# Edge-kernel setup and main loop: deeper gather ring for the node-boundary search, paced zero-fill of the scatter target, reordered ScalarE split copies

A Trainium2 kernel in raw Bass, reviewed for correctness before it was run.

## The reference

~~~python
import numpy as np
import jax
import jax.numpy as jnp
def _softmax(x, axis=-1):
    return jax.nn.softmax(x, axis=axis)
def _gelu(x):
    return jax.nn.gelu(x, approximate=True)
def _silu(x):
    return jax.nn.silu(x)
def _sigmoid(x):
    return jax.nn.sigmoid(x)
def _layernorm(x, axis=-1, eps=1e-05):
    m = jnp.mean(x, axis=axis, keepdims=True)
    v = jnp.var(x, axis=axis, keepdims=True)
    return (x - m) / jnp.sqrt(v + eps)
def _scatter_add(tgt, idx, src, axis=0):
    return tgt.at[idx].add(src)
def _segment_sum(src, seg, n):
    return jax.ops.segment_sum(src, seg, n)
kernel_name = 'mk_gnn_resnorm_d2_gnn_r8_5201cb'
def setup_inputs(seed: int=0):
    np.random.seed(seed)
    _w = jnp.asarray
    def _rec_inputs():
        import jax
        import jax.numpy as jnp
        _gk = jax.random.key(seed)
        x = -0.0009044 + 1 * jax.random.normal(jax.random.fold_in(_gk, 1), (12500, 32), jnp.float32)
        src = jax.random.randint(jax.random.fold_in(_gk, 2), (200000,), 0, 12500, jnp.int32)
        dst = jnp.minimum((12500 * jax.random.uniform(jax.random.fold_in(_gk, 3), (200000,)) ** 2.0).astype(jnp.int32), 99999)
        _o = jnp.argsort(dst, stable=True)
        src = src[_o]
        dst = dst[_o]
        edge_attr_10 = jax.random.uniform(jax.random.fold_in(_gk, 12), (200000, 10), jnp.float32, 0.0, 1)
        edge_attr_3 = 0.00109039 + 0.999626 * jax.random.normal(jax.random.fold_in(_gk, 13), (200000, 3), jnp.float32)
        edge_weight = jax.random.uniform(jax.random.fold_in(_gk, 14), (200000,), jnp.float32, 0.0, 0.999997)
        return (x, src, dst, edge_attr_10, edge_attr_3, edge_weight)
    x, src, dst, edge_attr_10, edge_attr_3, edge_weight = _rec_inputs()
    def _L0_gnn_setup():
        import jax, jax.numpy as jnp
        import numpy as np
        MUL = 16
        MOUT = 8
        TANH_GAIN = 1.593
        INV_SQRT3 = 0.5773502691896258
        PW_S = 0.17677669529663687
        PW_V = 0.25
        def _w3j_121():
            s2, s6 = (2 ** 0.5, 6 ** 0.5)
            M = np.zeros((5, 3, 3))
            M[0, 0, 1] = M[0, 1, 0] = 1 / s2
            M[1, 1, 2] = M[1, 2, 1] = 1 / s2
            M[2] = np.diag([-1.0, -1.0, 2.0]) / s6
            M[3, 0, 2] = M[3, 2, 0] = 1 / s2
            M[4] = np.diag([1.0, -1.0, 0.0]) / s2
            return jnp.asarray(np.transpose(M, (1, 0, 2)) / 5 ** 0.5, jnp.float32)
        W3J121 = _w3j_121()
        def _sph(edge_vec):
            n = edge_vec / jnp.linalg.norm(edge_vec, axis=1, keepdims=True)
            x, y, z = (n[:, 0], n[:, 1], n[:, 2])
            y1 = 3.0 ** 0.5 * n
            s15 = 15.0 ** 0.5
            y2 = jnp.stack([s15 * x * y, s15 * y * z, 5.0 ** 0.5 / 2 * (3 * z * z - 1), s15 * x * z, s15 / 2 * (x * x - y * y)], axis=1)
            return (y1, y2)
        def _forward(x, edge_src, edge_dst, edge_vec, emb, norm, W1, W2):
            N, E = (x.shape[0], edge_src.shape[0])
            xs = jnp.concatenate([x[edge_src, :8], x[edge_dst, :8]], axis=1)
            xv = jnp.concatenate([x[edge_src, 8:].reshape(E, 8, 3), x[edge_dst, 8:].reshape(E, 8, 3)], axis=1)
            y1, y2 = _sph(edge_vec)
            h = 2.0 ** 0.5 * jax.nn.relu(emb @ W1 / 10.0 ** 0.5)
            w = (h @ W2 / 16.0 ** 0.5).reshape(E, 7, MUL, MOUT)
            wa_s, wb_s, wa_g, wb_g, wc, wd, we = [w[:, i] for i in range(7)]
            s_out = PW_S * (jnp.einsum('eu,euw->ew', xs, wa_s) + INV_SQRT3 * jnp.einsum('eui,ei,euw->ew', xv, y1, wb_s))
            g_out = PW_S * (jnp.einsum('eu,euw->ew', xs, wa_g) + INV_SQRT3 * jnp.einsum('eui,ei,euw->ew', xv, y1, wb_g))
            v_out = PW_V * (INV_SQRT3 * jnp.einsum('eu,ek,euw->ewk', xs, y1, wc) + INV_SQRT3 * jnp.einsum('eui,euw->ewi', xv, wd) + jnp.einsum('eui,ea,iak,euw->ewk', xv, y2, W3J121, we))
            s_act = TANH_GAIN * jnp.tanh(s_out)
            gates = TANH_GAIN * jnp.tanh(g_out)
            edge_ftr = jnp.concatenate([s_act, (gates[:, :, None] * v_out).reshape(E, 24)], axis=1) * norm[:, None]
            return jax.ops.segment_sum(edge_ftr, edge_dst, num_segments=N)
        key = jax.random.key(seed)
        ks = jax.random.split(key, 8)
        N, E = (6250, 37500)
        return {'x': jax.random.normal(ks[0], (N, 32), jnp.float32), 'edge_src': jax.random.randint(ks[1], (E,), 0, N), 'edge_dst': jax.random.randint(ks[2], (E,), 0, N), 'edge_vec': jax.random.normal(ks[3], (E, 3), jnp.float32), 'emb': jax.random.uniform(ks[4], (E, 10), jnp.float32), 'norm': jax.random.uniform(ks[5], (E,), jnp.float32), 'W1': jax.random.normal(ks[6], (10, 16), jnp.float32), 'W2': jax.random.normal(ks[7], (16, 896), jnp.float32)}
    _L0_gnn_all = _L0_gnn_setup()
    _L0_gnn_in = {k: v for k, v in _L0_gnn_all.items() if k in ('W1', 'W2')}
    del _L0_gnn_all
    def _L1_gnn_setup():
        import jax, jax.numpy as jnp
        import numpy as np
        N_NODES = 12500
        N_EDGES = 200000
        DIM1 = 32
        LEAKY_SLOPE = 0.01
        key = jax.random.key(seed)
        k1, k2, k3, k4 = jax.random.split(key, 4)
        h = jax.random.normal(k1, (N_NODES, DIM1), dtype=jnp.float32)
        attn_w = jax.random.normal(k2, (2 * DIM1,), dtype=jnp.float32) * (1.0 / np.sqrt(2 * DIM1))
        src = jax.random.randint(k3, (N_EDGES,), 0, N_NODES, dtype=jnp.int32)
        dst = jax.random.randint(k4, (N_EDGES,), 0, N_NODES, dtype=jnp.int32)
        return {'h': h, 'attn_w': attn_w, 'src': src, 'dst': dst}
    _L1_gnn_all = _L1_gnn_setup()
    _L1_gnn_in = {k: v for k, v in _L1_gnn_all.items() if k in ('attn_w',)}
    del _L1_gnn_all
    return {'x': x, 'src': src, 'dst': dst, 'edge_attr_10': edge_attr_10, 'edge_attr_3': edge_attr_3, 'edge_weight': edge_weight, 'L0_gnn_W1': _L0_gnn_in['W1'], 'L0_gnn_W2': _L0_gnn_in['W2'], 'L1_gnn_attn_w': _L1_gnn_in['attn_w']}
def reference(x, src, dst, edge_attr_10, edge_attr_3, edge_weight, L0_gnn_W1, L0_gnn_W2, L1_gnn_attn_w):
    import jax
    import jax.numpy as jnp
    def _L0_gnn_ref(x, edge_src, edge_dst, edge_vec, emb, norm, W1, W2):
        import jax, jax.numpy as jnp
        import numpy as np
        MUL = 16
        MOUT = 8
        TANH_GAIN = 1.593
        INV_SQRT3 = 0.5773502691896258
        PW_S = 0.17677669529663687
        PW_V = 0.25
        def _w3j_121():
            s2, s6 = (2 ** 0.5, 6 ** 0.5)
            M = np.zeros((5, 3, 3))
            M[0, 0, 1] = M[0, 1, 0] = 1 / s2
            M[1, 1, 2] = M[1, 2, 1] = 1 / s2
            M[2] = np.diag([-1.0, -1.0, 2.0]) / s6
            M[3, 0, 2] = M[3, 2, 0] = 1 / s2
            M[4] = np.diag([1.0, -1.0, 0.0]) / s2
            return jnp.asarray(np.transpose(M, (1, 0, 2)) / 5 ** 0.5, jnp.float32)
        W3J121 = _w3j_121()
        def _sph(edge_vec):
            n = edge_vec / jnp.linalg.norm(edge_vec, axis=1, keepdims=True)
            x, y, z = (n[:, 0], n[:, 1], n[:, 2])
            y1 = 3.0 ** 0.5 * n
            s15 = 15.0 ** 0.5
            y2 = jnp.stack([s15 * x * y, s15 * y * z, 5.0 ** 0.5 / 2 * (3 * z * z - 1), s15 * x * z, s15 / 2 * (x * x - y * y)], axis=1)
            return (y1, y2)
        def _forward(x, edge_src, edge_dst, edge_vec, emb, norm, W1, W2):
            N, E = (x.shape[0], edge_src.shape[0])
            xs = jnp.concatenate([x[edge_src, :8], x[edge_dst, :8]], axis=1)
            xv = jnp.concatenate([x[edge_src, 8:].reshape(E, 8, 3), x[edge_dst, 8:].reshape(E, 8, 3)], axis=1)
            y1, y2 = _sph(edge_vec)
            h = 2.0 ** 0.5 * jax.nn.relu(emb @ W1 / 10.0 ** 0.5)
            w = (h @ W2 / 16.0 ** 0.5).reshape(E, 7, MUL, MOUT)
            wa_s, wb_s, wa_g, wb_g, wc, wd, we = [w[:, i] for i in range(7)]
            s_out = PW_S * (jnp.einsum('eu,euw->ew', xs, wa_s) + INV_SQRT3 * jnp.einsum('eui,ei,euw->ew', xv, y1, wb_s))
            g_out = PW_S * (jnp.einsum('eu,euw->ew', xs, wa_g) + INV_SQRT3 * jnp.einsum('eui,ei,euw->ew', xv, y1, wb_g))
            v_out = PW_V * (INV_SQRT3 * jnp.einsum('eu,ek,euw->ewk', xs, y1, wc) + INV_SQRT3 * jnp.einsum('eui,euw->ewi', xv, wd) + jnp.einsum('eui,ea,iak,euw->ewk', xv, y2, W3J121, we))
            s_act = TANH_GAIN * jnp.tanh(s_out)
            gates = TANH_GAIN * jnp.tanh(g_out)
            edge_ftr = jnp.concatenate([s_act, (gates[:, :, None] * v_out).reshape(E, 24)], axis=1) * norm[:, None]
            return jax.ops.segment_sum(edge_ftr, edge_dst, num_segments=N)
        return _forward(x, edge_src, edge_dst, edge_vec, emb, norm, W1, W2)
    def _L1_gnn_ref(h, attn_w, src, dst):
        import jax, jax.numpy as jnp
        import numpy as np
        N_NODES = 12500
        N_EDGES = 200000
        DIM1 = 32
        LEAKY_SLOPE = 0.01
        N, d = h.shape
        s_src = h @ attn_w[:d]
        s_dst = h @ attn_w[d:]
        e = s_src[src] + s_dst[dst]
        e = jnp.where(e >= 0, e, LEAKY_SLOPE * e)
        m = jax.ops.segment_max(e, dst, num_segments=N)
        ex = jnp.exp(e - m[dst])
        denom = jax.ops.segment_sum(ex, dst, num_segments=N)
        alpha = ex / denom[dst]
        out = jax.ops.segment_sum(h[src] * alpha[:, None], dst, num_segments=N)
        return out
    x = _layernorm(x + _L0_gnn_ref(x, src, dst, edge_attr_3, edge_attr_10, edge_weight, L0_gnn_W1, L0_gnn_W2), axis=-1)
    x = _layernorm(x + _L1_gnn_ref(x, L1_gnn_attn_w, src, dst), axis=-1)
    return x
_drawn_inputs = setup_inputs
def setup_inputs(seed=0):
    import zlib
    import numpy as np
    out = dict(_drawn_inputs(seed))
    spreads = {}
    factors = {}
    for name, (base, spread) in spreads.items():
        noise = np.random.default_rng([zlib.crc32(name.encode()), seed]).standard_normal(out[name].shape)
        drawn = base * np.exp(spread * noise) if base else spread * noise
        out[name] = jnp.asarray(drawn.astype(out[name].dtype))
    for name, factor in factors.items():
        out[name] = (out[name] * factor).astype(out[name].dtype)
    return out
~~~

## The kernel before

This version passed the check below.

Parts that the change does not touch are left out, as marked.

~~~python
import concourse.bass as bass
from concourse import mybir
from contextlib import ExitStack
def gnn_resnorm_kernel(nc, x, src, dst, emb, vec, weight, W1, W2, attn, out):
    f32 = mybir.dt.float32
    f32r = mybir.dt.float32r
    i32 = mybir.dt.int32
    ALU = mybir.AluOpType
    ACT = mybir.ActivationFunctionType
    AX = mybir.AxisListType
    N, DIM = x.shape
    E = src.shape[0]
    NEMB, HID = W1.shape
    P = 125
    EP = E // P
    NP = N // P
    assert P * EP == E and P * NP == N
    C = 40
    PAIRS = EP // (2 * C)
    GT = 4
    GW = GT * P
    GC = C // GT
    G2 = 2 * GC
    MO = 8
    NOUT = 6 * MO
    KF = 32
    NT = 3
    QF = 80
    FD = QF + NEMB
    FW = NT * KF
    HJ = HID // 2
    SB = 400
    EARLY = 60
    NSB = E // SB
    ZROW = E + 200
    PAD = 256
    R1 = DIM + 2
    BIG = 3.0e38
    EPS = 1e-5
    TG = 1.593
    PW_S, PW_V, INV3 = 0.17677669529663687, 0.25, 0.5773502691896258
    KS = PW_S / HID ** 0.5
    KV = PW_V / HID ** 0.5
    C121 = 1.5 ** 0.5
    def edges(ap, width):
        return ap.rearrange("(p c) f -> p c f", c=EP) if width > 1 else ap.rearrange("(p c) -> p c", c=EP)
    ctx = ExitStack()
    with ctx:
        def sb(name, shape, dt=f32):
            return ctx.enter_context(nc.sbuf_tensor(name, shape, dt))
        def sem(name):
            return ctx.enter_context(nc.semaphore(name))
        def dram(name, shape, dt=f32):
            return nc.dram_tensor(name, shape, dt, kind="Internal").ap()
# ... lines 55 to 57 left out
        xd_d = dram("xd_d", (E, DIM))
        sd_d = dram("sd_d", (E, 1))
        dir_d = dram("dir_d", (E, 3))
        keep_d = dram("keep_d", (E,))
# ... lines 62 to 86 left out
        G_ps = [ctx.enter_context(nc.psum_tensor(f"G_ps{i}", [128, 1024], f32)) for i in range(2)]
        T_ps = ctx.enter_context(nc.psum_tensor("T_ps", [128, 512], f32))
        H_ps = ctx.enter_context(nc.psum_tensor("H_ps", [128, 512], f32))
        R_ps = ctx.enter_context(nc.psum_tensor("R_ps", [128, 512], f32))
        Y_ps = ctx.enter_context(nc.psum_tensor("Y_ps", [128, 512], f32))
# ... lines 92 to 98 left out
        with ExitStack() as st:
            def sbt(name, shape, dt=f32):
                return st.enter_context(nc.sbuf_tensor(name, shape, dt))
            dst_i = sbt("dst_i", [P, EP], i32)
            dstf = sbt("dstf", [P, EP + 1])
            prev_i = sbt("prev_i", [P, 1], i32)
            keep = sbt("keep", [P, EP])
            dirv = sbt("dirv", [P, EP * 3])
            sq = sbt("sq", [P, EP * 3])
            s2 = sbt("s2", [P, EP])
            rn = sbt("rn", [P, EP])
            samp_b = sbt("samp_b", [P, NSB])
            samp_i = sbt("samp_i", [P, NSB], i32)
            node_i = sbt("node_i", [P, NP], i32)
            nodef = sbt("nodef", [P, NP])
            NF = 4
            JW = max(SB, NSB)
            junk = sbt("junk", [P, NF * JW], mybir.dt.bfloat16)
            cnt = sbt("cnt", [P, NP])
            blk_i = sbt("blk_i", [P, NP], i32)
            fine = sbt("fine", [P, NP])
            blkbuf = sbt("blkbuf", [P, NF * SB])
            w2s = sbt("w2s", [HID, 7 * 128])
            zeros = sbt("zeros", [P, 3200])
            w2x = sbt("w2x", [HID, NOUT * KF])
            w2d = sbt("w2d", [HID, NOUT * 4 * KF])
            w_hi = sbt("w_hi", [128, NOUT * HID], f32r)
            w1x = sbt("w1x", [128, 2 * 128])
            w1_hi = sbt("w1_hi", [128, 2 * 128], f32r)
            wr = sbt("wr", [HID, 128])
            head_row = sbt("head_row", [P, P])
# ... lines 130 to 136 left out
            with nc.Block() as block:
                @block.sync
                def _(sp):
# ... lines 140 to 146 left out
                        sp.dma_start(idx[h][:, :], edges(src, 1)[:, h * C:(h + 1) * C]).then_inc(S(f"b_idx{h}"), 16)
                    sp.dma_start(dirv[:, :], vec.rearrange("(p c) f -> p (c f)", c=EP)).then_inc(S("a_vec"), 16)
                    sp.dma_start(xn[:, :], x.rearrange("(p k) f -> p (k f)", k=NP)).then_inc(S("a_x"), 16)
                    sp.dma_start(w2s[:, :], W2).then_inc(S("a_w"), 16)
                    sp.dma_start(attn_b[:, :], attn.rearrange("(a f) -> a f", a=1).broadcast_to([P, 2 * DIM])).then_inc(S("a_w"), 16)
                    sp.wait_ge(S("a_wh0"), 1)
                    for i in range(4):
                        row = KF * i + QF - 2 * KF
                        for half in range(2):
                            sp.dma_start(w1x[row:row + NEMB, half * 128:(half + 1) * 128].rearrange("k (w j) -> k w j", j=HJ),
                                         W1[:, half * HJ:(half + 1) * HJ].rearrange("k (w j) -> k w j", w=1).broadcast_to([NEMB, 2 * MO, HJ])).then_inc(S("a_w1"), 16)
                    sp.wait_ge(S("a_dstf"), 1)
                    sp.dma_start(dstf_d.rearrange("a b -> (a b)").rearrange("(p c) -> p c", c=EP), dstf[:, 1:]).then_inc(S("a_dstd"), 16)
                    sp.wait_ge(S("a_zero"), 1)
                    for i in range(EP * DIM // 3200):
                        sp.dma_start(xd_d.rearrange("(p c) f -> p (c f)", c=EP)[:, i * 3200:(i + 1) * 3200], zeros[:, :]).then_inc(S("a_xd0"), 16)
                    sp.dma_start(sd_d.rearrange("(p c) a -> p (c a)", c=EP), zeros[:, 0:EP]).then_inc(S("a_xd0"), 16)
                    sp.dma_start(y0_d[E:E + PAD, :].rearrange("(a b) f -> a (b f)", a=64), zeros[0:64, 0:4 * DIM]).then_inc(S("a_pad"), 16)
                    sp.dma_start(y1_d[E:E + PAD, :].rearrange("(a b) f -> a (b f)", a=64), zeros[0:64, 0:4 * R1]).then_inc(S("a_pad"), 16)
                    sp.dma_start(end_d[0:1, :], zeros[0:1, 0:1]).then_inc(S("a_end"), 16)
                    sp.wait_ge(S("a_endf"), 1)
                    sp.dma_start(end_d[1:N + 1, :].rearrange("(p k) a -> p (k a)", k=NP), endf[:, :]).then_inc(S("a_end"), 16)
                    sp.wait_ge(S("a_end"), 32)
                    sp.dma_start(startf[:, :], end_d[0:N, :].rearrange("(p k) a -> p (k a)", k=NP)).then_inc(S("a_start"), 16)
                    sp.wait_ge(S("a_keep"), 1)
                    sp.dma_start(keep_d.rearrange("(p c) -> p c", c=EP), keep[:, :]).then_inc(S("a_out"), 16)
                    sp.wait_ge(S("a_dir"), 1)
                    sp.dma_start(dir_d.rearrange("(p c) f -> p (c f)", c=EP), dirv[:, :]).then_inc(S("a_out"), 16)
                    sp.wait_ge(S("a_out"), 32)
                    sp.wait_ge(S("a_pad"), 32)
                @block.gpsimd
                def _(pool):
                    nc.gpsimd.memset(prev_i[:, :], -1).then_inc(S("a_prev0"), 1)
                    nc.gpsimd.memset(ones[:, :], 1.0).then_inc(S("a_ones"), 1)
                    nc.gpsimd.memset(ident[:, :], 0.0).then_inc(S("a_id"), 1)
                    pool.wait_ge(S("a_id"), 1)
                    nc.gpsimd.affine_select(out=ident[:, :], in_=ident[:, :], compare_op=ALU.not_equal, fill=1.0, base=0,
                                            pattern=[[-1, 128]], channel_multiplier=1).then_inc(S("a_id"), 1)
                    nc.gpsimd.iota(node_i[:, :], [[1, NP]], base=0, channel_multiplier=NP).then_inc(S("a_iota"), 1)
                    nc.gpsimd.iota(part_i[:, :], [[0, 1]], base=0, channel_multiplier=1).then_inc(S("a_iota"), 1)
                    nc.gpsimd.memset(red[:, :], 0.0).then_inc(S("a_red"), 1)
                    pool.wait_ge(S("a_red"), 1)
                    nc.gpsimd.memset(w1x[:, :], 0.0).then_inc(S("a_wh0"), 1)
                    for i, (b, o0, nw, r0) in enumerate(((0, 0, 2 * MO, 0), (1, 3 * MO, 2 * MO, 0), (2, 2 * MO, MO, 0), (2, 5 * MO, MO, 64))):
                        blk = red[:, b * NOUT + o0:b * NOUT + o0 + nw]
# ... lines 192 to 199 left out
                    def early(i):
                        h, c = divmod(i, C)
                        if c == 0:
                            pool.wait_ge(S(f"b_idx{h}"), 16)
                        nc.gpsimd.indirect_dma_start(out=gx[h][:, c * DIM:(c + 1) * DIM], out_offset=None, in_=x,
                                                     in_offset=bass.IndirectOffsetOnAxis(idx[h][:, c:c + 1], 0)).then_inc(S(f"b_gx{h}"), 16)
                    for i in range(EARLY):
# ... lines 207 to 209 left out
                    for k in range(NP):
                        if k >= NF:
                            pool.wait_ge(S("a_fine"), k - NF + 1)
                        nc.gpsimd.indirect_dma_start(out=blkbuf[:, (k % NF) * SB:(k % NF + 1) * SB], out_offset=None, in_=dstf_d,
                                                     in_offset=bass.IndirectOffsetOnAxis(blk_i[:, k:k + 1], 0)).then_inc(S(f"a_fg{k % NF}"), 16)
                    pool.wait_ge(S("a_start"), 16)
                    nc.gpsimd.indirect_dma_start(out=endh[:, :], out_offset=None, in_=end_d,
                                                 in_offset=bass.IndirectOffsetOnAxis(idx1[:, :], 0)).then_inc(S("a_endh"), 16)
                    nc.gpsimd.indirect_dma_start(out=hx_keep[:, :], out_offset=None, in_=x,
                                                 in_offset=bass.IndirectOffsetOnAxis(head_i[:, :], 0)).then_inc(S("a_hx"), 16)
                    pool.wait_ge(S("a_link0"), 2)
                    nc.gpsimd.affine_select(out=link[:, :], in_=link[:, :], compare_op=ALU.is_gt, fill=0.0, base=0,
                                            pattern=[[1, P]], channel_multiplier=-1).then_inc(S("a_link"), 1)
                    pool.wait_ge(S("a_idx"), 1)
                    pool.wait_ge(S("a_x"), 16)
                    pool.wait_ge(S("a_xd0"), 16 * (EP * DIM // 3200 + 1))
                    for k in range(NP):
                        nc.gpsimd.indirect_dma_start(out=xd_d, out_offset=bass.IndirectOffsetOnAxis(first_i[:, k:k + 1], 0),
                                                     in_=xn[:, k * DIM:(k + 1) * DIM], in_offset=None,
                                                     bounds_check=E - 1, oob_is_err=False).then_inc(S("a_xd"), 16)
                    pool.wait_ge(S("a_xd"), 16 * NP)
                    pool.wait_ge(S("a_hx"), 16)
                    pool.wait_ge(S("a_link"), 1)
                @block.vector
                def _(dve):
                    n = [0]
                    def step(ins):
                        n[0] += 1
                        ins.then_inc(S("a_dve"), 1)
                        dve.wait_ge(S("a_dve"), n[0])
                    V = nc.vector
                    V.memset(zeros[:, :], 0.0).then_inc(S("a_zero"), 1)
                    dve.wait_ge(S("a_dst"), 16)
                    V.tensor_copy(dstf[:, 1:], dst_i[:, :]).then_inc(S("a_dstf"), 1)
# ... lines 244 to 249 left out
                    V.tensor_copy(head_i[:, :], dst_i[:, 0:1])
                    step(V.tensor_scalar(idx1[:, :], dstf[:, 1:2], 1.0, None, ALU.add))
                    V.memset(w2x[:, :], 0.0).then_inc(S("a_head"), 1)
                    dve.wait_ge(S("a_iota"), 2)
                    V.tensor_copy(partf[:, :], part_i[:, :])
                    step(V.tensor_copy(nodef[:, :], node_i[:, :]))
                    dve.wait_ge(S("a_id"), 2)
                    step(V.tensor_scalar(diag[:, :], ident[0:P, 0:P], headf[:, :], None, ALU.mult))
                    V.memset(t1[:, 0:1], 0.0).then_inc(S("a_diag"), 1)
                    dve.wait_ge(S("a_hrow"), 1)
                    V.tensor_scalar(link[:, :], R_ps[0:P, 0:P], tailf[:, :], None, ALU.is_equal).then_inc(S("a_link0"), 2)
                    dve.wait_ge(S("a_sampb"), 16)
                    step(V.tensor_copy(samp_b[:, :], samp_i[:, :]))
                    for k in range(NP):
                        if k >= NF:
                            dve.wait_ge(S("a_coarse"), k - NF + 1)
                        V.tensor_scalar(junk[:, (k % NF) * JW:(k % NF) * JW + NSB], samp_b[:, :], nodef[:, k:k + 1], None, ALU.is_le, ALU.add,
                                        accum_out=cnt[:, k:k + 1]).then_inc(S("a_coarse"), 1)
                    dve.wait_ge(S("a_coarse"), NP)
                    step(V.tensor_scalar(tn[:, 0:NP], cnt[:, :], -1.0, 0.0, ALU.add, ALU.max))
                    V.tensor_copy(blk_i[:, :], tn[:, 0:NP]).then_inc(S("a_blk"), 1)
                    for k in range(NP):
                        dve.wait_ge(S(f"a_fg{k % NF}"), 16 * (k // NF + 1))
                        if k >= NF:
                            dve.wait_ge(S("a_fine"), k - NF + 1)
                        V.tensor_scalar(junk[:, (k % NF) * JW:(k % NF) * JW + SB], blkbuf[:, (k % NF) * SB:(k % NF + 1) * SB], nodef[:, k:k + 1], None,
                                        ALU.is_le, ALU.add, accum_out=fine[:, k:k + 1]).then_inc(S("a_fine"), 1)
                    dve.wait_ge(S("a_fine"), NP)
                    V.scalar_tensor_tensor(endf[:, :], tn[:, 0:NP], float(SB), fine[:, :], ALU.mult, ALU.add).then_inc(S("a_endf"), 1)
                    dve.wait_ge(S("a_endf"), 1)
# ... lines 280 to 292 left out
                    for o, f0, i, k in ((0, 0, 0, KS), (0, 16, 1, KS * INV3 * 3.0 ** 0.5), (1, 0, 2, KS),
                                        (1, 16, 3, KS * INV3 * 3.0 ** 0.5), (4, 0, 4, KV * INV3 * 3.0 ** 0.5), (4, 16, 6, KV * C121)):
                        V.tensor_scalar(w2o[:, o, :, f0:f0 + 16], w2v[:, i], k, None, ALU.mult).then_inc(S("a_w2x"), 1)
                    for o, f0 in ((2, 0), (3, 16), (5, 0)):
                        V.tensor_copy(w2o[:, o, :, f0:f0 + 16], wrv).then_inc(S("a_w2x"), 1)
# ... lines 298 to 301 left out
                    step(V.tensor_tensor(sq[:, :], dirv[:, :], dirv[:, :], ALU.mult))
                    V.tensor_reduce(s2[:, :], sq[:, :].rearrange("p (c a) -> p c a", a=3), AX.X, ALU.add).then_inc(S("a_s2"), 1)
                    dve.wait_ge(S("a_sqrt"), 1)
                    step(V.reciprocal(rn[:, :], s2[:, :]))
# ... lines 306 to 355 left out
        with ExitStack() as st:
            def sbt(name, shape, dt=f32):
                return st.enter_context(nc.sbuf_tensor(name, shape, dt))
# ... lines 359 to 369 left out
            F = two("F", C1 * FW)
            PCG = 2
            PCW = PCG * GT
            HL = [sbt(f"HL{h}", [P, PCW * 4 * FW], f32r) for h in range(2)]
            O = two("O", C1 * DIM)
            Z = two("Z", C1 * DIM)
            zr = sbt("zr", [P, C * DIM])
            tmp = sbt("tmp", [P, C * 48])
            FT = [sbt(f"FT{k}", [128, NT * GW], f32r) for k in range(2)]
# ... lines 379 to 397 left out
            NPC = 4
            PCF = DIM // NPC
            assert PCF == MO
            SP = GC // PCG
            AHEAD = 4
            NG = PAIRS * G2
            NCH = 2 * PAIRS
            with nc.Block() as block:
# ... lines 406 to 493 left out
                def _(act):
                    A = nc.scalar
                    HSCALE = (2.0 / NEMB) ** 0.5
                    def spread(ch, h, t):
                        act.wait_ge(S(f"b_ld{h}"), t * 64 + 64)
                        if some(ch):
                            act.wait_ge(S("b_fs"), ch * NPC)
                        xvv = xv[h][:, :].rearrange("p (c f) -> p f c", f=DIM)
                        xtv = xt[:, :].rearrange("p (f c) -> p f c", c=C1)[:, :, 1:]
                        A.activation(xtv[:, 0:8], xvv[:, 0:8], ACT.Copy).then_inc(S("b_sp"), 1)
                        A.activation(xtv[:, 8:DIM].rearrange("p (a u) c -> p a u c", a=3), xvv[:, 8:DIM].rearrange("p (u a) c -> p a u c", a=3), ACT.Copy).then_inc(S("b_sp"), 1)
                    def gather_sums(ch, h, t):
                        act.wait_ge(S(f"b_z{h}"), t * NPC + NPC)
                        if some(ch):
                            act.wait_ge(S("b_st"), ch * 16)
                        A.activation(zr[:, :].rearrange("p (c f) -> p c f", f=DIM), Z[h][:, :].rearrange("p (f c) -> p c f", c=C1)[:, 1:], ACT.Copy).then_inc(S("b_zr"), 1)
                    def copy_rows(i, ch, h, t):
                        g = gx[h][:, :].rearrange("p (c f) -> p c f", f=DIM)
                        if i == 0:
                            act.wait_ge(S(f"b_gx{h}"), t * 16 * C + 16 * C)
                            if not isinstance(ch, int) or ch > 1:
                                act.wait_ge(S("b_lo"), ch * SP - SP)
                            A.activation(Fv[h][:, :, 0:8], g[:, :, 0:8], ACT.Copy).then_inc(S("b_fa"), 1)
                        if i == 1:
                            A.activation(Fv[h][:, :, 32:80].rearrange("p c (a u) -> p c a u", a=3)[:, :, :, 0:8],
                                         g[:, :, 8:32].rearrange("p c (u a) -> p c a u", a=3), ACT.Copy).then_inc(S("b_fa"), 1)
                        if i == 2:
                            act.wait_ge(S(f"b_ld{h}"), t * 64 + 64)
                            A.activation(Fv[h][:, :, QF:FD], em[h][:, :].rearrange("p (c f) -> p c f", f=NEMB), ACT.Copy).then_inc(S("b_fa"), 1)
                    def high(pc, q, ch, h, r):
                        if q == 0 and r == 0:
                            act.wait_ge(S("b_d"), ch * 3 + 3)
                            act.wait_ge(S("b_fa"), ch * 3 + 3)
                        if r == 0 and (not isinstance(pc, int) or pc > 1):
                            act.wait_ge(S("b_T"), (pc * PCG - PCG) * NT)
                        A.activation(HLp[(h * SP + q) % 2][:, :, :, r, 0, :], Fv[h][:, q * PCW:(q + 1) * PCW].rearrange("p c (t f) -> p c t f", f=KF),
                                     ACT.Copy).then_inc(S("b_hi"), 1)
                    def low_again(pc, q, h):
                        act.wait_ge(S("b_lo"), pc + 1)
                        v = HLv[(h * SP + q) % 2]
                        A.activation(v[:, :, 1, 1, :], v[:, :, 0, 1, :].bitcast(f32), ACT.Copy).then_inc(S("b_lo2"), 1)
                    def out_of_T(n, k, i):
                        act.wait_ge(S("b_T"), n * NT + i + 1)
                        if i == 0 and (not isinstance(n, int) or n > 1):
                            act.wait_ge(S("b_G"), n * 3 - 3)
                        A.activation(FT[k][:, i * GW:(i + 1) * GW], T_ps[:, 0:GW], ACT.Copy).then_inc(S("b_FT"), 1)
                    def relu(n, k, i):
                        act.wait_ge(S("b_H"), n * 2 + i + 1)
                        if i == 0 and (not isinstance(n, int) or n > 1):
                            act.wait_ge(S("b_mul"), n * 3 - 3)
                        A.activation(hid[k][:, i * GW:(i + 1) * GW], H_ps[:, 0:GW], ACT.Relu, scale=HSCALE).then_inc(S("b_hid"), 1)
                    def out_of_R(n, k):
                        act.wait_ge(S("b_R"), n + 1)
                        if not isinstance(n, int) or n > 1:
                            act.wait_ge(S("b_Y"), n - 1)
                        A.activation(rt[k][:, :], R_ps[0:NOUT, 0:GW], ACT.Copy).then_inc(S("b_rt"), 1)
                    def tanh(m):
                        act.wait_ge(S("b_Y"), m * 2 + 2)
                        if some(m):
                            act.wait_ge(S("b_gs"), m * 2)
                        A.activation(th[:, :].rearrange("p (c f) -> p c f", f=16),
                                     Y_ps[0:P, 0:W2G * NOUT].rearrange("p (c f) -> p c f", f=NOUT)[:, :, 0:16], ACT.Tanh).then_inc(S("b_th"), 1)
                    def turn(t, first=False, last=False):
                        for g in range(G2):
                            n, k, gc, h = t * G2 + g, g % 2, g % GC, g // GC
                            more1 = not (last and g == G2 - 1)
                            more2 = not (last and g >= G2 - 2)
                            if g % 2 == 0 and not (first and g < 4):
                                tanh(t * GC + (g - 4) // 2)
                            pt = (g + AHEAD) // PCG
                            split, sh, sq = t * 2 * SP + pt, pt // SP % 2, pt % SP
                            if more1:
                                relu(n + 1, 1 - k, 0)
                            if more2:
                                out_of_T(n + 2, k, 0)
                            if g % 2 == 0 and not (last and g + AHEAD >= G2):
                                high(split, sq, t * 2 + pt // SP, sh, 0)
                            if more1:
                                relu(n + 1, 1 - k, 1)
                            if more2:
                                out_of_T(n + 2, k, 1)
                            if g % 2 == 0 and not (last and g + AHEAD >= G2):
                                high(split, sq, t * 2 + pt // SP, sh, 1)
                            if g % 2 == 1 and not (last and g - 1 + AHEAD >= G2):
                                low_again(split, sq, sh)
                            if more2:
                                out_of_T(n + 2, k, 2)
                            if not (first and g == 0):
                                out_of_R(n - 1, 1 - k)
                            if gc == 0:
                                if not (last and h == 1):
                                    spread(t * 2 + h + 1, 1 - h, t + h)
                                if not first:
                                    gather_sums(t * 2 + h - 2, h, t - 1)
                            if not (last and h == 1) and 0 < gc < 4:
                                copy_rows(gc - 1, t * 2 + h + 1, 1 - h, t + h)
                    act.wait_ge(S("b_init"), 9)
                    spread(0, 0, 0)
                    for i in range(3):
                        copy_rows(i, 0, 0, 0)
                    for i in range(2):
                        high(i, i, 0, 0, 0)
                        high(i, i, 0, 0, 1)
                        low_again(i, i, 0)
                    for n in range(2):
# ... lines 599 to 612 left out
                def _(pe):
                    Tn = nc.tensor
                    def transposes(n, g, pc, i):
                        if i == 0 and g % PCG == 0:
                            pe.wait_ge(S("b_lo2"), pc + 1)
                        if some(n) or i > 0:
                            pe.wait_ge(S("b_FT"), n * NT + i)
                        for c in range(GT):
# ... lines 621 to 706 left out
                def _(dve):
                    V = nc.vector
                    def carry_x(ch, h):
                        if some(ch):
                            dve.wait_ge(S("b_fs"), ch * NPC)
                        a = xt[:, :].rearrange("p (f c) -> p f c", c=C1)[:, :, 0]
                        V.tensor_copy(a[:, 0:8], Fv[1 - h][:, C - 1, 8:16]).then_inc(S("b_cx"), 1)
                        V.tensor_copy(a[:, 8:DIM].rearrange("p (a u) -> p a u", a=3),
                                      Fv[1 - h][:, C - 1, 32:80].rearrange("p (a u) -> p a u", a=3)[:, :, 8:16]).then_inc(S("b_cx"), 1)
                    def fill(i, ch, h, t):
                        if i == 0:
# ... lines 718 to 720 left out
                            if not isinstance(ch, int) or ch > 1:
                                dve.wait_ge(S("b_lo"), ch * SP - SP)
                                dve.wait_ge(S("b_hi"), ch * 2 * SP - 2 * SP)
                        f0 = 8 if i == 0 else 32 + 16 * (i - 1) + 8
                        V.tensor_tensor_scan(out=F[h][:, f0 * C1:(f0 + 8) * C1], data0=kp[h][:, :], data1=xt[:, i * 8 * C1:(i + 1) * 8 * C1],
                                             initial=0.0, op0=ALU.mult, op1=ALU.add).then_inc(S("b_fs"), 1)
                    def along(ch, h):
                        dve.wait_ge(S("b_fs"), ch * NPC + NPC)
                        dve.wait_ge(S("b_fa"), ch * 3 + 2)
                        if some(ch):
# ... lines 731 to 733 left out
                    def low(pc, q, h):
                        dve.wait_ge(S("b_hi"), pc * 2 + 2)
                        v = HLp[(h * SP + q) % 2]
                        V.tensor_tensor(v[:, :, :, 0, 1, :], Fv[h][:, q * PCW:(q + 1) * PCW].rearrange("p c (t f) -> p c t f", f=KF),
                                        v[:, :, :, 0, 0, :].bitcast(f32), ALU.subtract).then_inc(S("b_lo"), 1)
                    def multiply(n, k, i):
# ... lines 740 to 742 left out
                        if some(n):
                            if i == 0:
                                dve.wait_ge(S("b_addp"), n)
                            else:
                                dve.wait_ge(S("b_add"), n)
                        gv = G_ps[(k * 3 + i) % 2][:, :].rearrange("p (a e) -> p a e", a=2)[:, :, 0:GW]
                        V.tensor_tensor(prod[i][:, :].rearrange("p (a e) -> p a e", a=2), gv, hid[k][:, :].rearrange("p (a e) -> p a e", a=2), ALU.mult).then_inc(S("b_mul"), 1)
                    def add(n, k):
                        dve.wait_ge(S("b_mul"), n * 3 + 3)
                        if not isinstance(n, int) or n > 1:
                            dve.wait_ge(S("b_R"), n - 1)
                        q = prod_t[:, 2 * GW:].rearrange("p (i a e) -> p i a e", i=2, a=2)
# ... lines 755 to 762 left out
                            if q == 0:
                                dve.wait_ge(S(f"b_lp{h}"), t * 48 + 48)
                            dve.wait_ge(S("b_Y"), m * 2 + 2)
                            dve.wait_ge(S("b_th"), m + 1)
                            if some(m):
                                dve.wait_ge(S("b_o"), m)
                            V.tensor_tensor(pav, yv[:, :, 16:24].rearrange("p c (w a) -> p c w a", a=1).broadcast_to([P, W2G, MO, 3]),
                                            drp[h][:, c0 * 3:(c0 + W2G) * 3].rearrange("p (c w a) -> p c w a", w=1, a=3).broadcast_to([P, W2G, MO, 3]),
                                            ALU.mult).then_inc(S("b_pa"), 1)
                            V.scalar_tensor_tensor(pgv, thv[:, :, 8:16], TG, nrm, ALU.mult, ALU.mult).then_inc(S("b_gs"), 1)
                            V.scalar_tensor_tensor(ov[:, :, 0:8], thv[:, :, 0:8], TG, nrm, ALU.mult, ALU.mult).then_inc(S("b_gs"), 1)
                        if i == 1:
                            dve.wait_ge(S("b_pa"), m + 1)
                            V.tensor_tensor(pbv, pav, yv[:, :, 24:48].rearrange("p c (a w) -> p c w a", a=3), ALU.add).then_inc(S("b_yr"), 2)
                    def carry_sums(ch, h, t):
                        dve.wait_ge(S(f"b_z{1 - h}"), (t + h) * NPC) if not isinstance(t, int) or t + h > 0 else None
                        V.tensor_copy(O[h][:, :].rearrange("p (f c) -> p f c", c=C1)[:, :, 0], Z[1 - h][:, :].rearrange("p (f c) -> p f c", c=C1)[:, :, C]).then_inc(S("b_cs"), 1)
                    def sums(i, ch, h, t):
                        if i == 0:
                            dve.wait_ge(S("b_cs"), ch + 1)
                            dve.wait_ge(S("b_o"), ch * (GC // 2) + GC // 2)
                            if not isinstance(ch, int) or ch > 1:
                                dve.wait_ge(S("b_zr"), ch - 1)
                        part = slice(i * PCF * C1, (i + 1) * PCF * C1)
                        V.tensor_tensor_scan(out=Z[h][:, part], data0=kpp[h][:, :], data1=O[h][:, part],
                                             initial=0.0, op0=ALU.mult, op1=ALU.add).then_inc(S(f"b_z{h}"), 1)
                    def turn(t, first=False, last=False):
                        for g in range(G2):
                            n, k, gc, h = t * G2 + g, g % 2, g % GC, g // GC
                            feat = not (last and h == 1)
                            nxt = (t * 2 + h + 1, 1 - h, t + h)
                            prv = (t * 2 + h - 1, 1 - h, t - 1 + h)
                            with_post = g % 2 == 0 and not (first and g < 4)
                            pm = t * GC + (g - 4) // 2
                            pq = (g - 4) // 2 % GC
                            ph, pt = pq // (GC // 2), t - 1 if g < 4 else t
                            pq %= GC // 2
                            multiply(n, k, 0)
                            multiply(n, k, 1)
                            if with_post:
                                post(0, pm, ph, pq, pt)
                            multiply(n, k, 2)
                            if with_post:
                                post(1, pm, ph, pq, pt)
                            add(n, k)
                            if feat:
# ... lines 809 to 813 left out
                                elif gc == 4:
                                    along(nxt[0], nxt[1])
                            if g % 2 == 0 and not (last and g + AHEAD >= G2):
                                split = (g + AHEAD) // PCG
                                low(t * 2 * SP + split, split % SP, split // SP % 2)
                            if not (first and h == 0):
                                if gc == 2:
                                    carry_sums(*prv)
# ... lines 822 to 848 left out
                    for i in range(NPC):
                        sums(i, NCH - 1, 1, PAIRS - 1)
                    dve.wait_ge(S("b_z1"), PAIRS * NPC)
                    V.tensor_copy(hx_keep[:, :], Z[1][:, :].rearrange("p (f c) -> p f c", c=C1)[:, :, C]).then_inc(S("b_tail"), 1)
                    dve.wait_ge(S("b_tail"), 1)
        NPIECE = 4
        KP = NP // NPIECE
# ... lines 856 to 858 left out
        def layer_norm(dve, step, i, v, out_v, sq_t, st, key):
            V = nc.vector
# ... lines 861 to 872 left out
        with ExitStack() as st:
            def sbt(name, shape, dt=f32):
                return st.enter_context(nc.sbuf_tensor(name, shape, dt))
# ... lines 876 to 881 left out
            with nc.Block() as block:
# ... lines 883 to 886 left out
                def _(pool):
# ... lines 888 to 890 left out
                    nc.gpsimd.indirect_dma_start(out=y0_d, out_offset=bass.IndirectOffsetOnAxis(fix_i[:, :], 0),
                                                 in_=fixr[:, :], in_offset=None).then_inc(S("c_fixw"), 16)
                    pool.wait_ge(S("c_fixw"), 16)
                    for k in range(NP):
# ... lines 895 to 908 left out
                def _(dve):
# ... lines 910 to 914 left out
                    V = nc.vector
# ... lines 916 to 918 left out
                    for i in range(NPIECE):
# ... lines 920 to 925 left out
                        step(V.tensor_tensor(sq, x1, bc(attn_b[:, DIM:2 * DIM]), ALU.mult))
                        V.tensor_reduce(sd[:, i * KP:(i + 1) * KP], sq, AX.X, ALU.add).then_inc(S("c_sd"), 1)
                        dve.wait_ge(S("c_sd"), i + 1)
                        step(V.tensor_tensor(sq, x1, bc(attn_b[:, 0:DIM]), ALU.mult))
                        V.tensor_reduce(x1v[:, :, DIM:DIM + 1], sq, AX.X, ALU.add).then_inc(S("c_x1e"), 1)
                @block.scalar
                def _(act):
# ... lines 933 to 943 left out
        with ExitStack() as st:
            def sbt(name, shape, dt=f32):
                return st.enter_context(nc.sbuf_tensor(name, shape, dt))
# ... lines 947 to 961 left out
            Z = two("Zb", C * R1)
            with nc.Block() as block:
                @block.sync
                def _(sp):
                    def load(ch, h, t):
# ... lines 967 to 974 left out
                        sp.sem_inc(S("go_sp"), 1)
                        sp.dma_start(sdr[h][:, :], sd_d.rearrange("(p c) a -> p (c a)", c=EP)[:, bass.ds(ch * C, C)]).then_inc(S(f"d_ld{h}"), 16)
                        sp.dma_start(kp[h][:, :], edges(keep_d, 1)[:, bass.ds(ch * C, C)]).then_inc(S(f"d_ld{h}"), 16)
                    def store(ch, h, t):
# ... lines 979 to 1011 left out
                def _(dve):
                    V = nc.vector
                    STEPS = 6
# ... lines 1015 to 1061 left out
        with ExitStack() as st:
            def sbt(name, shape, dt=f32):
                return st.enter_context(nc.sbuf_tensor(name, shape, dt))
# ... lines 1065 to 1073 left out
            with nc.Block() as block:
# ... lines 1075 to 1083 left out
                def _(pool):
# ... lines 1085 to 1087 left out
                    nc.gpsimd.indirect_dma_start(out=y1_d, out_offset=bass.IndirectOffsetOnAxis(fix_i[:, :], 0),
                                                 in_=fixr[:, :], in_offset=None).then_inc(S("e_fixw"), 16)
                    pool.wait_ge(S("e_fixw"), 16)
                    for k in range(NP):
# ... lines 1092 to 1094 left out
                def _(dve):
# ... lines 1096 to 1100 left out
                    V = nc.vector
                    mt = tail1[:, DIM + 1:DIM + 2]
                    V.tensor_scalar(dm[:, :], ident[0:P, 0:P], mt, None, ALU.mult).then_inc(S("e_dm"), 1)
                    step(V.tensor_scalar(am[:, :], linkT[:, :], -1.0, BIG, ALU.add, ALU.mult))
                    dve.wait_ge(S("e_mrow"), 1)
# ... lines 1106 to 1109 left out
                    step(V.tensor_tensor(sm[:, 1:2], sm[:, 0:1], fixr[:, DIM + 1:DIM + 2], ALU.max))
                    V.tensor_scalar(dm[:, :], ident[0:P, 0:P], sm[:, 1:2], None, ALU.mult).then_inc(S("e_dm"), 1)
                    dve.wait_ge(S("e_mrow"), 2)
                    step(V.tensor_scalar(am[:, :], Y_ps[0:P, 0:P], mt, 0.0, ALU.subtract, ALU.max))
# ... lines 1114 to 1144 left out
_INS = ["x", "src", "dst", "edge_attr_10", "edge_attr_3", "edge_weight", "L0_gnn_W1", "L0_gnn_W2", "L1_gnn_attn_w"]
def kernel(**inputs):
# ... lines 1147 to 1152 left out
    for name in _INS:
        a = _np.ascontiguousarray(inputs[name])
        arrays[f"in_{name}"] = a
        args.append(nc.dram_tensor(f"in_{name}", a.shape, _mybir.dt.from_np(a.dtype), kind="ExternalInput").ap())
    shape = inputs["x"].shape
    args.append(nc.dram_tensor("out_0", shape, _mybir.dt.float32, kind="ExternalOutput").ap())
# ... lines 1159 to 1162 left out
~~~

## The change

The setup stage doubles the ring for the per-node block gathers from four slots to eight, so more indirect loads are in flight while VectorE counts. The last four zero-fill stores of `xd_d` are paced by the progress of that count, so that bulk stores do not compete with the gathers. The zero-fill of `sd_d` moves to the padding semaphore, because the scatter into `xd_d` need not wait for it. In the main loop ScalarE issues both `high` copies earlier in each even group, so VectorE's `low` can start sooner.

~~~diff
--- before.py
+++ after.py
@@ -29,8 +29,9 @@
     FD = QF + NEMB
     FW = NT * KF
     HJ = HID // 2
     SB = 400
+    ZEARLY = 12
     EARLY = 60
     NSB = E // SB
     ZROW = E + 200
     PAD = 256
@@ -110,9 +111,9 @@
             samp_b = sbt("samp_b", [P, NSB])
             samp_i = sbt("samp_i", [P, NSB], i32)
             node_i = sbt("node_i", [P, NP], i32)
             nodef = sbt("nodef", [P, NP])
-            NF = 4
+            NF = 8
             JW = max(SB, NSB)
             junk = sbt("junk", [P, NF * JW], mybir.dt.bfloat16)
             cnt = sbt("cnt", [P, NP])
             blk_i = sbt("blk_i", [P, NP], i32)
@@ -158,10 +159,12 @@
                     sp.wait_ge(S("a_dstf"), 1)
                     sp.dma_start(dstf_d.rearrange("a b -> (a b)").rearrange("(p c) -> p c", c=EP), dstf[:, 1:]).then_inc(S("a_dstd"), 16)
                     sp.wait_ge(S("a_zero"), 1)
                     for i in range(EP * DIM // 3200):
+                        if i >= ZEARLY:
+                            sp.wait_ge(S("a_fine"), 12 * (i - ZEARLY) + 8)
                         sp.dma_start(xd_d.rearrange("(p c) f -> p (c f)", c=EP)[:, i * 3200:(i + 1) * 3200], zeros[:, :]).then_inc(S("a_xd0"), 16)
-                    sp.dma_start(sd_d.rearrange("(p c) a -> p (c a)", c=EP), zeros[:, 0:EP]).then_inc(S("a_xd0"), 16)
+                    sp.dma_start(sd_d.rearrange("(p c) a -> p (c a)", c=EP), zeros[:, 0:EP]).then_inc(S("a_pad"), 16)
                     sp.dma_start(y0_d[E:E + PAD, :].rearrange("(a b) f -> a (b f)", a=64), zeros[0:64, 0:4 * DIM]).then_inc(S("a_pad"), 16)
                     sp.dma_start(y1_d[E:E + PAD, :].rearrange("(a b) f -> a (b f)", a=64), zeros[0:64, 0:4 * R1]).then_inc(S("a_pad"), 16)
                     sp.dma_start(end_d[0:1, :], zeros[0:1, 0:1]).then_inc(S("a_end"), 16)
                     sp.wait_ge(S("a_endf"), 1)
@@ -172,9 +175,9 @@
                     sp.dma_start(keep_d.rearrange("(p c) -> p c", c=EP), keep[:, :]).then_inc(S("a_out"), 16)
                     sp.wait_ge(S("a_dir"), 1)
                     sp.dma_start(dir_d.rearrange("(p c) f -> p (c f)", c=EP), dirv[:, :]).then_inc(S("a_out"), 16)
                     sp.wait_ge(S("a_out"), 32)
-                    sp.wait_ge(S("a_pad"), 32)
+                    sp.wait_ge(S("a_pad"), 48)
                 @block.gpsimd
                 def _(pool):
                     nc.gpsimd.memset(prev_i[:, :], -1).then_inc(S("a_prev0"), 1)
                     nc.gpsimd.memset(ones[:, :], 1.0).then_inc(S("a_ones"), 1)
@@ -221,9 +224,9 @@
                     nc.gpsimd.affine_select(out=link[:, :], in_=link[:, :], compare_op=ALU.is_gt, fill=0.0, base=0,
                                             pattern=[[1, P]], channel_multiplier=-1).then_inc(S("a_link"), 1)
                     pool.wait_ge(S("a_idx"), 1)
                     pool.wait_ge(S("a_x"), 16)
-                    pool.wait_ge(S("a_xd0"), 16 * (EP * DIM // 3200 + 1))
+                    pool.wait_ge(S("a_xd0"), 16 * (EP * DIM // 3200))
                     for k in range(NP):
                         nc.gpsimd.indirect_dma_start(out=xd_d, out_offset=bass.IndirectOffsetOnAxis(first_i[:, k:k + 1], 0),
                                                      in_=xn[:, k * DIM:(k + 1) * DIM], in_offset=None,
                                                      bounds_check=E - 1, oob_is_err=False).then_inc(S("a_xd"), 16)
@@ -563,18 +566,18 @@
                             pt = (g + AHEAD) // PCG
                             split, sh, sq = t * 2 * SP + pt, pt // SP % 2, pt % SP
                             if more1:
                                 relu(n + 1, 1 - k, 0)
+                            if g % 2 == 0 and not (last and g + AHEAD >= G2):
+                                high(split, sq, t * 2 + pt // SP, sh, 0)
                             if more2:
                                 out_of_T(n + 2, k, 0)
                             if g % 2 == 0 and not (last and g + AHEAD >= G2):
-                                high(split, sq, t * 2 + pt // SP, sh, 0)
+                                high(split, sq, t * 2 + pt // SP, sh, 1)
                             if more1:
                                 relu(n + 1, 1 - k, 1)
                             if more2:
                                 out_of_T(n + 2, k, 1)
-                            if g % 2 == 0 and not (last and g + AHEAD >= G2):
-                                high(split, sq, t * 2 + pt // SP, sh, 1)
                             if g % 2 == 1 and not (last and g - 1 + AHEAD >= G2):
                                 low_again(split, sq, sh)
                             if more2:
                                 out_of_T(n + 2, k, 2)
@@ -774,9 +777,10 @@
                         if i == 1:
                             dve.wait_ge(S("b_pa"), m + 1)
                             V.tensor_tensor(pbv, pav, yv[:, :, 24:48].rearrange("p c (a w) -> p c w a", a=3), ALU.add).then_inc(S("b_yr"), 2)
                     def carry_sums(ch, h, t):
-                        dve.wait_ge(S(f"b_z{1 - h}"), (t + h) * NPC) if not isinstance(t, int) or t + h > 0 else None
+                        if not isinstance(t, int) or t + h > 0:
+                            dve.wait_ge(S(f"b_z{1 - h}"), (t + h) * NPC)
                         V.tensor_copy(O[h][:, :].rearrange("p (f c) -> p f c", c=C1)[:, :, 0], Z[1 - h][:, :].rearrange("p (f c) -> p f c", c=C1)[:, :, C]).then_inc(S("b_cs"), 1)
                     def sums(i, ch, h, t):
                         if i == 0:
                             dve.wait_ge(S("b_cs"), ch + 1)
~~~

## The check

The check is the build for the chip, then a run in the instruction-level simulator with its race detector on. The run must end, and the outputs must be finite and agree with the reference within bounds. The ways it can end:

A. it passes
B. a data race: two accesses to the same memory (SBUF, PSUM or DRAM) that nothing orders, a PSUM bank conflict among them
C. a semaphore race: a wait that different increments can meet, or an increment or clear that is not ordered with a wait and can change what the wait sees
D. deadlock or hang: instructions wait on each other for ever, whether the build finds the cycle, the simulator stops, or the run times out
E. NaN or inf turns up in an output or on the way
F. wrong values: finite, but they differ from the reference by more than the check allows
G. a read of memory that was never written or still holds another tile's data, or an access out of bounds
H. the build refuses the kernel: no space, an operand or instruction that the hardware rules do not allow, or a check of the builder such as low-precision accumulation
I. the chip stops the program with an error

## The review, before the run

**Pacing waits on the sync queue (highest risk).**
- `EP * DIM // 3200` is 51200 / 3200 = 16, so i = 12..15 wait for `a_fine` ≥ 8, 20, 32, 44. VectorE raises `a_fine` NP = 100 times, so every value is reached.
- A cycle would need a count below 44 to depend on a DMA queued behind these waits. Those are the last `xd_d` zeros, the `sd_d` and pad zeros, `end_d`, `startf`, `keep_d` and `dir_d`.
- GpSimd waits for `a_start` and `a_xd0` only after its gather loop. `a_endf` comes after `dve.wait_ge(S("a_fine"), NP)`.
- The gathers read `dstf_d`, which is stored before the zeros. `samp_i` is int32 and is not loaded in the sync code from the `idx` loads onward, all of which is shown. No cycle.

**`a_xd0` and `a_pad`.**
- `a_xd0` now gets 16 DMAs, 256 in all, and the scatter waits for exactly 256. Every zero therefore lands before any row of `xn`.
- `a_pad` gets three DMAs, and `sp.wait_ge(S("a_pad"), 48)` takes the full sum. This drains the `sd_d` store before the block ends, so `zeros` can be freed and a later stage can write `sd_d`.
- Both waits are for full totals, so no partial DMA count can satisfy them.

**Ring of eight.**
- `blkbuf` slot k % 8 is refilled after `a_fine` ≥ k − 7, which means count k − 8 has read it.
- `a_fg{k % NF}` expects 16·(k // 8 + 1). Gather k + 8 is issued only after VectorE has passed the wait for gather k, so two DMAs never share one semaphore in flight.
- `junk` reuse has the matching `a_coarse` and `a_fine` waits. The first eight fine counts follow `a_coarse` ≥ NP.
- Only VectorE raises `a_fine`, in order.
- Four more semaphore names are needed. The visible names leave room under the 256 that the Trainium skill's overview page gives.

**SBUF.**
- `junk` grows from 4000 to 8000 bytes per partition and `blkbuf` from 6400 to 12800, which is 10.4 KB more.
- The visible tensors of this stage come to about 150 KB. The main stage's `F`, `HL`, `O`, `Z`, `FT`, `zr` and `tmp` alone take about 102 KB, and with `xv`, `hid`, `prod` and the rest it is probably about as large.
- The skill's SBUF page gives about 208 KiB usable. Persistent tensors and seven lines of this stage are hidden, so this cannot be closed exactly.

**`high` moved earlier.**
- For even n, pc = n/2 + 2, so `high(…, 0)` waits for `b_T` ≥ 6(pc − 1) = 3n + 6. In the previous group `out_of_T(n + 1, …, 2)` already waited for the same value, so this wait never newly blocks.
- It proves the transposes of pc − 2 are done with the same `HLp` slot. Those waited for `b_lo2`, hence for `low`, so VectorE's read is also finished.
- At q = 0 (g = 6 and 16) it waits for `b_d`, of which VectorE's `along` at gc = 4 supplies the first increment and GpSimd's `along` at gc = 5 the other two. The new order puts that wait before `out_of_T(n + 2, k, 0)`.
- That copy itself needs `b_G` ≥ 3n + 3, so G(n) must precede it. Of the products, `along` needs only those up to group n − 1's, whose relu and FT copies ScalarE has already issued. No cycle.
- `high(…, 1)` has no wait of its own and follows `high(…, 0)` on one in-order engine. The `b_hi` order and totals are unchanged, so `low`'s `pc * 2 + 2` and `fill`'s count still mean the same.
- The relative order relu 0, T 0, relu 1, T 1, T 2 is unchanged, so the handover of `H_ps` and `T_ps` with TensorE stands and no new PSUM bank overlap appears.

**Safe in a line each.**
- `carry_sums` is the same condition written as a statement.
- Shapes, indices and dtypes are unchanged apart from ring widths, and slices reach at most 8·500 and 8·400.
- Arithmetic is unchanged, so numerics are too.
- No new read of unwritten memory: every ring slot is filled by its gather before VectorE reads it.

**Least trust:** the SBUF total of the setup stage after the ring doubled, then the `b_d` wait in `high`.

A 87%, B 2%, C 2%, D 3%, E 0.5%, F 1%, G 0.5%, H 3.5%, I 0.5%.

Forecast: A.

## The result

The version passed the check.

## Which parts matter

Each of these was run through the same check:

- the change without its part at lines 114 to 163 (from `NF = 4`) of the kernel before: failed with a semaphore race ("SemaphoreRace: Pool (I-734) waits for semaphore $115 a_xd0 >= 256, which can be met by SP (I-76) (incremented it to 16), SP (I-77) (incremented it to 32), SP (I-78) (incremented it to 48), SP (I-79) (incremented it to 64), SP (I-80) (incremented it to 80), SP (I-81) (incremented it to 96), SP (I-82) (incremented it to 112), SP (I-83) (incremented it to 128), SP (I-84) (incremented it to 144), SP (I-85) (incremented it to 160), SP (I-86) (incremented it to 176), SP (I-87) (incremented it to 192), SP (I-88) (incremented it to 208), SP (I-89) (incremented i")
- the change without its part at lines 176 to 176 (from `sp.wait_ge(S("a_pad"), 32)`) of the kernel before: failed with a semaphore race ("SemaphoreRace: SP (I-1686) waits for semaphore $117 a_pad >= 32, which can be met by SP (I-96) (incremented it to 16), SP (I-97) (incremented it to 32) and also by SP (I-97) (incremented it to 32), SP (I-98) (incremented it to 48): on hardware the wait may pass after either.")
- the change without its part at lines 225 to 567 (from `pool.wait_ge(S("a_xd0"), 16 * (EP * DIM // 3200 + 1))`) of the kernel before: deadlocked ("DeadlockException: Deadlock detected! / simulate(): machine quiescent with 5 timeline(s) still parked — deadlock: /   core 0 I-1692: parked on SemWait { wait: SyncWait { sync_type: semaphore, id: 97, ant_name: Some("barrier_Pool_Activation_PE_DVE_SP_release"), wait_mode: sem_ge_imm, wait_value: Some(1), wait_reg: None }, receive_overhead_ns: 4 }")

## Why

**The zero-fill of `xd_d` before the scatter.** SP writes zeros to `xd_d` with 51200 / 3200 = 16 stores, each adding 16 to `a_xd0`. Pool then scatters rows of `xn` into the same DRAM. Their order rests on `pool.wait_ge(S("a_xd0"), 16 * (EP * DIM // 3200))`, which is 256. It is safe because the `sd_d` store now adds to `a_pad`, so 256 is the full total and no subset of the stores can reach it.

Two runs bear on that equality.
- With the part at lines 114 to 163 left out, `sd_d` is a seventeenth increment of `a_xd0` while Pool still waits for 256. The tool reported a semaphore race on `a_xd0 >= 256`: sixteen of seventeen stores could satisfy the wait with one store to `xd_d` still in flight.
- With the part at lines 225 to 567 left out, Pool waits for 272 against a total of 256, and the run deadlocked. In code order SP's sixteen stores come first. Pool's wait comes later, after its gather loop and before its scatter loop. SP has nothing left that adds to `a_xd0`, so Pool cannot pass. The printed line shows one timeline parked on a barrier that names all five engines, which fits engines held behind Pool but does not name Pool's wait. That variant also loses the inserted `high(split, sq, t * 2 + pt // SP, sh, 0)`, so the run alone does not separate the two. The count above is enough for the hang.

**The drain of the block.** Three stores now add to `a_pad`: `sd_d`, `y0_d` and `y1_d`. They read `zeros`, which belongs to this stage's stack. `sp.wait_ge(S("a_pad"), 48)` is the full sum. With 32 kept, the tool reported that the wait can be met by I-96 and I-97 and also by I-97 and I-98, so one store could still be in flight when SP goes on.

**The paced stores.** Stores 12 to 15 wait for `a_fine` ≥ 8, 20, 32 and 44. VectorE raises it by one per column of 125 nodes, 100 times in all. Nothing that those counts need sits behind the waits: `dstf_d` is stored earlier in SP's order, and Pool waits for `a_xd0` only after its gather loop. Moving that Pool wait above the gathers would close a cycle: SP waits for counts, VectorE for gathers, and Pool for the zeros (not run).

**The ring of eight.** Pool refills slot `k % NF` after `pool.wait_ge(S("a_fine"), k - NF + 1)`, which is k − 7, so count k − 8 has read it. VectorE waits on `a_fg{k % NF}` for 16 · (k // 8 + 1). Gather k + 8 needs count k, which follows the wait for gather k, so each semaphore has one DMA in flight. A wait one lower on Pool's side would let a gather overwrite a slot being read (not run).

**`high` moved earlier.** For even n its `b_T` wait is 6(pc − 1) = 3n + 6 with pc = n/2 + 2. That equals the wait of `out_of_T(n + 1, …, 2)` in the previous group, so it adds no new block. At g = 6 and 16 it also waits for `b_d`. VectorE's `along` two groups earlier supplies the first increment of that and GpSimd's `along` one group earlier the other two (the increments of `b_d` are left out), from relu and FT copies that ScalarE has already issued. `high(…, 1)` still follows `high(…, 0)` on one engine, so `low`'s `pc * 2 + 2` keeps its meaning.

**Not settled.** No run isolates the ring depth, the pacing or the complete `high` move. The full pass shows that they work together and that the larger `junk` and `blkbuf` fit. It does not show that any of them saves time. Some TensorE lines that would close the `high` order by reading are left out.

## On a chip

The pass does not show whether pacing and the deeper ring help on a chip: the Trainium skill's DMA page says that DMAs issued from SP and GpSimd run on the same 16 engines and interleave, and no chip timing is shown. The same page says that only the full semaphore count means all data has landed; the waits for 256 and 48 meet that rule, so neither wait gives a reason to expect a different order on hardware.

## The review in hindsight

The review was right. What decided it was treating the moved `sd_d` increment as one edit with two waits, and checking each against its new total: "`a_xd0` now gets 16 DMAs, 256 in all" and "`a_pad` gets three DMAs". The runs with parts left out each break at least one of those totals: two failed as a semaphore race on the wait concerned, and one, which also lost a `high` call, deadlocked.

It also looked for a cycle through the `a_fine` pacing by listing what sits behind the paced stores, and it worked out the `b_T` value of the moved `high` for a general even n.

Its least-trusted place, the SBUF total, could not be closed from the visible lines. It said so, and the build accepted the kernel.

## What to carry to other kernels

When a DMA's increment moves from one semaphore to another, recount both totals and recheck every wait on both. Here a wait below the total was a semaphore race, and a version whose wait stood above the total deadlocked. The Trainium skill's DMA page gives the reason for the first: an intermediate count does not tell which bytes have landed. So let a wait on several DMAs that may be in flight together ask for their full sum.
